# A change to a kernel

A Trainium2 kernel in Tile for eight cores. Each change is traced through the code before it is run; then its result is given, and at the end why.

## The inputs

From the reference program:

~~~python
kernel_name = 'mk_flamingo_gated_d1_seqx_r2_b094e6'
~~~

The reference program's inputs, by name, type and shape, before any split over the cores:

~~~text
x: bfloat16 [2, 1024, 2048]
ctx_4096: bfloat16 [2, 2048, 2048]
g_xattn: bfloat16 [1]
g_ffn: bfloat16 [1]
L0_xattn_x1_scale: bfloat16 [1]
L0_xattn_x1_zp: bfloat16 [1]
L0_xattn_x2_scale: bfloat16 [1]
L0_xattn_x2_zp: bfloat16 [1]
L0_ffn_W_up: bfloat16 [2048, 2048]
L0_ffn_gate_w: bfloat16 [4, 2048]
L0_ffn_expert_bias: bfloat16 [4]
L0_ffn_lora_A: bfloat16 [4, 8, 2048]
L0_ffn_lora_B: bfloat16 [4, 2048, 8]
~~~

## The kernel

This version passes the check below.

~~~python
from contextlib import ExitStack
import concourse.bass as bass
import concourse.tile as tile
from concourse import mybir
from concourse.libnrt import (
    PhysicalAddress,
    get_dma_mask_from_physical,
    logical_to_physical_core_id,
)
F32 = mybir.dt.float32
F16 = mybir.dt.float16
BF = mybir.dt.bfloat16
ALU = mybir.AluOpType
ACTF = mybir.ActivationFunctionType
ENG = mybir.EngineType
GROUPS = [list(range(8))]
P = 128
D = 2048
ARMS = 512
SHIFT = 1024.0
def input_shard_spec():
    return {
        "x": ("core_a", ("core_b", "hbm"), None),
        "ctx_4096": ("core_a", None, None),
    }
def _core(arm, rank):
    lg = arm.logical - arm.logical % 8 + rank
    ph = logical_to_physical_core_id(lg, arm.node_id_4, trn_type="TRN2")
    return ph, PhysicalAddress.from_phys(ph, node_id=arm.node_id_4)
def _bits(m):
    return bin(m).count("1")
def kernel(tc: tile.TileContext, ins: dict, outs: list) -> None:
    nc = tc.nc
    V, A, G, T, S = nc.vector, nc.scalar, nc.gpsimd, nc.tensor, nc.sync
    out = outs[0]
    x_in = ins["x"].rearrange("b (t p) d -> p (b t) d", p=P)
    c_in = ins["ctx_4096"].rearrange("b (i p) d -> p (b i) d", p=P)
    out_v = out.rearrange("b (r t p) o -> p (b r) t o", t=2, p=P)
    with ExitStack() as es:
        es.enter_context(
            tc.manual_schedule(engines={ENG.PE, ENG.DVE, ENG.Activation, ENG.Pool, ENG.SP})
        )
        const = es.enter_context(tc.tile_pool(name="const", bufs=1))
        work = es.enter_context(tc.tile_pool(name="work", bufs=1))
        psA = es.enter_context(tc.tile_pool(name="psA", bufs=4, space=bass.MemoryType.PSUM))
        psB = es.enter_context(tc.tile_pool(name="psB", bufs=4, space=bass.MemoryType.PSUM))
        sh = es.enter_context(tc.tile_pool(name="sh", bufs=1))
        stage = es.enter_context(tc.tile_pool(name="stage", bufs=1))
        K4 = 4096
        WARM = 32
        wpool = es.enter_context(tc.tile_pool(name="wt", bufs=1))
        def pa(shape, dt):
            return psA.tile(shape, dt, tag="pa", name="pa")
        def pb(shape, dt):
            return psB.tile(shape, dt, tag="pb", name="pb")
        sc2 = const.tile([P, 2], BF, name="sc2")
        sc1 = const.tile([P, 2], BF, name="sc1")
        scg = const.tile([P, 2], BF, name="scg")
        eb = const.tile([P, 4], BF, name="eb")
        q2ctx = ExitStack()
        q2pool = q2ctx.enter_context(tc.tile_pool(name="q2", bufs=1))
        cx = [q2pool.tile([P, D], BF, name=f"c{k}") for k in range(16)]
        cq = [c[:].bitcast(F16) for c in cx]
        xt = [sh.tile([P, D], BF, name=f"x{t}", offset=(4 + t) * K4) for t in range(2)]
        a_nat = const.tile([P, D], BF, name="a_nat")
        lb_nat = const.tile([P, 4, P], BF, name="lb_nat")
        def scalar_load(tile_, k, n):
            G.dma_start(out=tile_[:, k : k + 1], in_=ins[n][:].partition_broadcast(P))
        scalar_load(sc1, 0, "L0_xattn_x1_scale")
        scalar_load(sc1, 1, "L0_xattn_x1_zp")
        scalar_load(sc2, 0, "L0_xattn_x2_scale")
        scalar_load(sc2, 1, "L0_xattn_x2_zp")
        eps, junk1 = const.tile([P, 1], F32, name="eps"), const.tile([P, 1], F32, name="junk1")
        warm = const.tile([P, P], BF, name="warm")
        V.memset(eps[:], 1e-5)
        A.activation(junk1[:], eps[:], ACTF.Sqrt)
        for n in range(4):
            S.dma_start(out=xt[0][:, n * 512 : n * 512 + 512], in_=x_in[:, 0, n * 512 : n * 512 + 512])
        for n in range(2):
            S.dma_start(out=xt[1][:, n * 1024 : n * 1024 + 1024], in_=x_in[:, 1, n * 1024 : n * 1024 + 1024])
        S.dma_start(out=a_nat[0:32, :], in_=ins["L0_ffn_lora_A"].rearrange("e r h -> (e r) h"))
        S.dma_start(out=a_nat[32:36, :], in_=ins["L0_ffn_gate_w"][:, :])
        for n in range(2):
            S.dma_start(out=cx[0][:, n * 1024 : n * 1024 + 1024], in_=c_in[:, 0, n * 1024 : n * 1024 + 1024])
        for k in (1, 2, 3):
            S.dma_start(out=cx[k][:], in_=c_in[:, k, :])
        for k, n in enumerate(("g_xattn", "g_ffn")):
            S.dma_start(out=scg[:, k : k + 1], in_=ins[n][:].partition_broadcast(P))
        for k in (4, 5, 6):
            S.dma_start(out=cx[k][:], in_=c_in[:, k, :])
        idb = const.tile([P, P], BF, name="idb")
        idh = const.tile([P, P], F16, name="idh")
        for idt in (idb, idh):
            G.memset(idt[:], 0.0)
            G.affine_select(
                out=idt[:], in_=idt[:], compare_op=ALU.not_equal, fill=1.0, base=0,
                pattern=[[-1, P]], channel_multiplier=1,
            )
        lbT = const.tile([P, 512], BF, name="lbT")
        zm = [const.tile([P, P], BF, name=f"zm{t}") for t in range(2)]
        inv = const.tile([P, 2], F32, name="inv")
        zz = const.tile([P, 2], F32, name="zz")
        nz1 = const.tile([P, 1], F32, name="nz1")
        nz2 = const.tile([P, 1], F32, name="nz2")
        th = const.tile([P, 2], F32, name="th")
        cs = const.tile([P, 1], F32, name="cs")
        cxs = const.tile([P, 1], F32, name="cxs")
        czz = const.tile([P, 1], F32, name="czz")
        cfs = th[:, 1:2]
        qx = [stage.tile([P, D], F16, name=f"qx{t}") for t in range(2)]
        q1T = work.tile([P, 16, 2 * P], F16, name="q1T")
        xp = [sh.tile([P, D], F32, name="xp0", offset=0), work.tile([P, D], F32, name="xp1")]
        wtm = [wpool.tile([P, 16, P], BF, name=f"wtm{p}") for p in range(2)]
        wta = [wpool.tile([P, 8, 16 * P], BF, name=f"wta{p}") for p in range(2)]
        AT = const.tile([P, 16, 36], BF, name="AT")
        ccA = ExitStack()
        def send_w():
            G.tensor_tensor(hold[:], wtm[0][:, 15, 0:1], wtm[1][:, 15, 0:1], ALU.add)
            cc = ccA.enter_context(
                tc.collective(replica_groups=GROUPS, sems=10, shared_outs=[w[:] for w in wta])
            )
            for arm in tc.SwitchCoreId([ENG.Pool], n=ARMS):
                me = arm.logical % 8
                def end(p, slot, d, sem):
                    _, at = _core(arm, me ^ d)
                    return bass.Dst(wta[p][:, slot, :], rid=at.rid, pnc=at.pnc, write_sem=sem.sem)
                cross = get_dma_mask_from_physical(arm.pa.phys, _core(arm, me ^ 4)[0])
                assert _bits(cross) == 8
                def send(transfers):
                    cc.remote_dma_fused(
                        [bass.RemoteDMATransfer(dma_engine_mask=m, srcs=[src], dsts=dsts) for m, src, dsts in transfers]
                    )
                def own(p):
                    near, far = cc.sems[5 * p : 5 * p + 2]
                    src = wtm[p][:].rearrange("p a b -> p (a b)")
                    to_near = [end(p, me, d, near) for d in (0, 1, 2)]
                    to_far = (cross, src, [end(p, me, 4, far)])
                    send([(0xFFFF, src, to_near)])
                    send([to_far])
                def relay_far(p):
                    far, pair, die = cc.sems[5 * p + 1 : 5 * p + 4]
                    cc.wait_inc(far, 8, acquire=[wta[p][:, me ^ 4, :]])
                    send([(0xFFFF, wta[p][:, me ^ 4, :], [end(p, me ^ 4, 1, pair), end(p, me ^ 4, 2, die)])])
                def relay_near(p):
                    near, _, pair = cc.sems[5 * p : 5 * p + 3]
                    cc.wait_inc(near, 48, acquire=[wta[p][:, me ^ d, :] for d in (0, 1, 2)])
                    send([(0xFFFF, wta[p][:, me ^ 2, :], [end(p, me ^ 2, 1, pair)])])
                    cc.wait_inc(pair, 32, acquire=[wta[p][:, me ^ d, :] for d in (3, 5)])
                def last(p):
                    die, pair2 = cc.sems[5 * p + 3 : 5 * p + 5]
                    cc.wait_inc(die, 16, acquire=[wta[p][:, me ^ 6, :]])
                    send([(0xFFFF, wta[p][:, me ^ 6, :], [end(p, me ^ 6, 1, pair2)])])
                    cc.wait_inc(pair2, 16, acquire=[wta[p][:, me ^ 7, :]])
                G.tensor_copy(hold[:], cx[14][:, 0:1])
                own(0)
                relay_far(0)
                relay_near(0)
                last(0)
                own(1)
                relay_far(1)
                relay_near(1)
                last(1)
        def quant_a(k, eng=V, sl=slice(0, D)):
            if eng is not A:
                eng.tensor_scalar(cq[k][:, sl], cx[k][:, sl], inv[:, 1:2], zz[:, 1:2], ALU.mult, ALU.add)
            else:
                A.activation(cq[k][:, sl], cx[k][:, sl], ACTF.Identity, bias=zz[:, 1:2], scale=inv[:, 1:2])
        halves = (slice(0, 1024), slice(1024, D))
        def quant_b(k, sl=slice(0, D), eng=V):
            eng.tensor_scalar(cq[k][:, sl], cq[k][:, sl], SHIFT, SHIFT + 255.0, ALU.max, ALU.min)
        def load_c(k):
            V.memset(cx[k][:, 0:2], 0.0)
            S.dma_start(out=cx[k][:], in_=c_in[:, k, :])
        def small(name, w=1):
            return const.tile([P, w], F32, name=name)
        sta = [const.tile([P, 4, 6], F32, name=f"sta{t}") for t in range(2)]
        stb = [const.tile([P, 4, 6], F32, name=f"stb{t}") for t in range(2)]
        def stat(st, src, n):
            V.bn_stats(st[:, n, :], src[:, n * 512 : (n + 1) * 512])
        def rstd(st, tag):
            mv, rs = small(f"mv{tag}", 2), small(f"rs{tag}")
            V.bn_aggr(mv[:], st[:].rearrange("p a b -> p (a b)"))
            sd = small(f"sd{tag}")
            A.activation(sd[:], mv[:, 1:2], ACTF.Sqrt, bias=eps[:])
            return mv, sd, rs
        def ln_coef(t):
            mv, sd, nm, a1, b1 = (small(f"{n}a{t}", w) for n, w in (("mv", 2), ("sd", 1), ("nm", 1), ("a1", 1), ("b1", 1)))
            V.bn_aggr(mv[:], sta[t][:].rearrange("p a b -> p (a b)"))
            A.activation(sd[:], mv[:, 1:2], ACTF.Sqrt, bias=epss[:], scale=ssq[:])
            V.tensor_scalar(nm[:], mv[:, 0:1], -1.0, None, ALU.mult)
            return sd, nm, a1, b1
        def ln_coef2(t, co, between):
            sd, nm, a1, b1 = co
            V.reciprocal(a1[:], sd[:])
            between()
            V.tensor_scalar(b1[:], nm[:], a1[:], zz[:, 0:1], ALU.mult, ALU.add)
        def ln_quant(t, co, lo, hi, step):
            a1, b1 = co[2:]
            sl = slice(lo * 512, hi * 512)
            if step == 0:
                V.tensor_scalar(qx[t][:, sl], xt[t][:, sl], a1[:], b1[:], ALU.mult, ALU.add)
            else:
                V.tensor_scalar(qx[t][:, sl], qx[t][:, sl], SHIFT, SHIFT + 255.0, ALU.max, ALU.min)
        def q_transpose(pt, t, lo, hi, at=0, evict=True):
            n = 4 * (hi - lo)
            for r in range(n):
                kc = 4 * lo + r
                T.transpose(pt[:, at + r, :], qx[t][:, kc * P : (kc + 1) * P], idh[:])
            if evict:
                evict_q(pt, t, lo, hi, at)
            return pt, t, lo, hi, at
        def evict_q(pt, t, lo, hi, at):
            A.activation(
                q1T[:, 4 * lo : 4 * hi, t * P : (t + 1) * P], pt[:, at : at + 4 * (hi - lo), :], ACTF.Identity, bias=nz1[:]
            )
        def x_prime_a(t):
            rsum = small(f"rsum{t}")
            A.activation(xp[t][:], qx[t][:], ACTF.Identity, bias=nz1[:], accum_out=rsum[:])
            return rsum
        def x_prime_b(t, rsum):
            nb = small(f"nb{t}")
            V.tensor_scalar(nb[:], rsum[:], czz[:], None, ALU.mult)
            return nb
        def x_prime_c(t, nb):
            A.activation(xp[t][:], xt[t][:], ACTF.Identity, bias=nb[:])
        accp = [pa, pb]
        acc = [[None] * 4, [None] * 4]
        def mm1(t, n, k):
            if k == 0:
                acc[t][n] = accp[t]([P, 512], F32)
            T.matmul(
                acc[t][n][:], q1T[:, k, t * P : (t + 1) * P], cq[k][:, n * 512 : (n + 1) * 512],
                start=(k == 0), stop=(k == 15),
            )
        def mm1_row(t, k):
            for n in range(4):
                mm1(t, n, k)
        hold = const.tile([P, 1], BF, name="hold")
        ssq, epss = small("ssq"), small("epss")
        wu = pb([P, 4, P], F32)
        def keep_warm(n):
            for k in range(n):
                T.matmul(wu[:, k % 4, :], warm[:], warm[:], start=True, stop=True)
        for n in range(3):
            stat(sta[0], xt[0], n)
            if n == 0:
                V.memset(warm[:], 0.0)
                keep_warm(WARM)
        G.tensor_tensor(ssq[:], sc1[:, 0:1], sc1[:, 0:1], ALU.mult)
        G.tensor_scalar(epss[:], ssq[:], 1e-5, None, ALU.mult)
        G.tensor_scalar(zz[:, 0:1], sc1[:, 1:2], SHIFT, None, ALU.add)
        G.tensor_scalar(nz1[:], zz[:, 0:1], -1.0, None, ALU.mult)
        stat(sta[0], xt[0], 3)
        co0 = ln_coef(0)
        V.reciprocal(inv[:, 1:2], sc2[:, 0:1])
        stat(sta[1], xt[1], 0)
        G.tensor_scalar(zz[:, 1:2], sc2[:, 1:2], SHIFT, None, ALU.add)
        ln_coef2(0, co0, lambda: None)
        quant_a(0, A, halves[0])
        quant_a(0, G, halves[1])
        G.tensor_tensor(cs[:], sc1[:, 0:1], sc2[:, 0:1], ALU.mult)
        G.tensor_scalar(nz2[:], zz[:, 1:2], -1.0, None, ALU.mult)
        wts = const.tile([P, 4], F32, name="wts")
        for e in range(4):
            G.memset(wts[:, e : e + 1], float(4 - e))
        def mm1_012(k):
            for n in range(3):
                mm1(1, n, k)
        def pq(n):
            return pb([P, n, P], F16)
        ln_quant(0, co0, 0, 1, 0)
        ln_quant(0, co0, 0, 1, 1)
        q_transpose(pq(4), 0, 0, 1)
        stat(sta[1], xt[1], 1)
        pt_ = pa([P, 16, 64], BF)
        for hc in range(16):
            T.transpose(pt_[:, hc, 0:36], a_nat[0:36, hc * P : (hc + 1) * P], idb[0:36, 0:36])
        A.copy(AT[:], pt_[:, :, 0:36])
        quant_b(0, halves[0])
        stat(sta[1], xt[1], 2)
        quant_b(0, halves[1])
        mm1_row(0, 0)
        keep_warm(1)
        quant_a(1, G, slice(768, D))
        quant_a(1, A, slice(0, 768))
        stat(sta[1], xt[1], 3)
        co1 = ln_coef(1)
        quant_b(1, slice(0, 768))
        ln_coef2(1, co1, lambda: quant_b(1, slice(768, D)))
        mm1_row(0, 1)
        quant_a(2, G, halves[1])
        quant_a(2, A, halves[0])
        ln_quant(1, co1, 0, 1, 0)
        quant_b(2, halves[0])
        ln_quant(1, co1, 0, 1, 1)
        q_transpose(pq(4), 1, 0, 1)
        mm1(0, 0, 2)
        mm1(0, 1, 2)
        quant_a(3, G)
        quant_b(2, halves[1])
        load_c(7)
        load_c(8)
        mm1(0, 2, 2)
        mm1(0, 3, 2)
        ln_quant(0, co0, 1, 4, 0)
        ln_quant(0, co0, 1, 4, 1)
        quant_b(3)
        A.activation(th[:], scg[:], ACTF.Tanh)
        A.activation(junk1[:], eps[:], ACTF.Sqrt)
        ptx = pq(8)
        for k in range(3):
            mm1_012(k)
        q_transpose(ptx, 0, 1, 3)
        ln_quant(1, co1, 1, 4, 0)
        ln_quant(1, co1, 1, 4, 1)
        mm1_row(0, 3)
        mm1_012(3)
        late = q_transpose(ptx, 1, 1, 2, evict=False)
        q_transpose(ptx, 0, 3, 4, 4)
        evict_q(*late)
        quant_a(4, G)
        quant_b(4)
        load_c(9)
        for arm in tc.SwitchCoreId([ENG.SP], n=ARMS):
            for p in range(2):
                r0 = p * 1024 + arm.logical % 8 * P
                S.dma_start_transpose(out=wtm[p][:], in_=ins["L0_ffn_W_up"][r0 : r0 + P, :])
        mm1_row(0, 4)
        quant_a(5)
        quant_b(5)
        load_c(10)
        mm1_row(0, 5)
        q_transpose(ptx, 1, 2, 4)
        mm1_012(4)
        mm1_012(5)
        for k in range(6):
            mm1(1, 3, k)
        rsum = [x_prime_a(t) for t in range(2)]
        LAST = 10
        on_pool = (6, 8, 10)
        for k in range(6, 17):
            if k < 16:
                if k == 14:
                    send_w()
                if k < 15:
                    quant_a(k, G if k in on_pool else A if k == 12 else V)
                else:
                    for sl in halves:
                        quant_a(k, V, sl)
                        quant_b(k, sl)
            if 6 < k < 15:
                quant_b(k - 1)
                if 9 < k + 4 < 16:
                    load_c(k + 4)
            if k == 14:
                quant_b(k)
            if k == 10:
                V.tensor_scalar(cxs[:], th[:, 0:1], cs[:], None, ALU.mult)
                V.tensor_scalar(czz[:], cxs[:], nz2[:], None, ALU.mult)
            if k == 11:
                nb = [x_prime_b(t, rsum[t]) for t in range(2)]
            if k == 13:
                x_prime_c(0, nb[0])
            if k == 15:
                x_prime_c(1, nb[1])
        for k in range(6, LAST):
            mm1_row(0, k)
            mm1_row(1, k)
        x1 = xp
        h = [q[:].bitcast(BF) for q in qx]
        hT = [sh.tile([P, 16, P], BF, name=f"hT{t}", offset=(2 + t) * K4) for t in range(2)]
        def evict1(t, n):
            sl = slice(n * 512, (n + 1) * 512)
            V.scalar_tensor_tensor(x1[t][:, sl], acc[t][n][:], cxs[:], xp[t][:, sl], ALU.mult, ALU.add)
            if n > 0:
                stat(stb[t], x1[t], n - 1)
            if n == 3:
                stat(stb[t], x1[t], 3)
        def ln2(t):
            mv, sd, rs = rstd(stb[t], f"b{t}")
            V.reciprocal(rs[:], sd[:])
            nm = small(f"nmb{t}")
            V.tensor_scalar(nm[:], mv[:, 0:1], rs[:], -1.0, ALU.mult, ALU.mult)
            for n in range(4):
                sl = slice(n * 512, (n + 1) * 512)
                if n % 2 == 0:
                    A.activation(h[t][:, sl], x1[t][:, sl], ACTF.Identity, bias=nm[:], scale=rs[:])
                else:
                    V.tensor_scalar(h[t][:, sl], x1[t][:, sl], rs[:], nm[:], ALU.mult, ALU.add)
        def h_transpose(t, half):
            pt = pa([P, 8, P], BF)
            for k in range(8):
                hc = 8 * half + k
                T.transpose(pt[:, k, :], h[t][:, hc * P : (hc + 1) * P], idb[:])
            dst = hT[t][:, 8 * half : 8 * half + 8, :]
            if half == 0:
                A.copy(dst[:, 0:4, :], pt[:, 0:4, :])
                A.copy(dst[:, 4:8, :], pt[:, 4:8, :])
            else:
                V.tensor_copy(dst, pt[:])
        zT = [const.tile([P, P], BF, name=f"zT{t}") for t in range(2)]
        def gate(t):
            pg = pa([P, 36], F32)
            for hc in range(16):
                T.matmul(pg[:], hT[t][:, hc, :], AT[:, hc, :], start=(hc == 0), stop=(hc == 15))
            lg, mx, wm, wx, oh = (
                small(f"lg{t}", 4), small(f"mx{t}"), small(f"wm{t}", 4), small(f"wx{t}"), small(f"oh{t}", 4)
            )
            V.tensor_tensor(lg[:], pg[:, 32:36], eb[:], ALU.add)
            V.tensor_reduce(mx[:], lg[:], mybir.AxisListType.X, ALU.max)
            V.scalar_tensor_tensor(wm[:], lg[:], mx[:], wts[:], ALU.is_equal, ALU.mult)
            V.tensor_reduce(wx[:], wm[:], mybir.AxisListType.X, ALU.max)
            V.tensor_scalar(oh[:], wm[:], wx[:], None, ALU.is_equal)
            V.tensor_tensor(
                zm[t][:].rearrange("p (j e r) -> p j e r", j=4, e=4),
                pg[:, 0:32].rearrange("p (e r) -> p e r", e=4).unsqueeze(1).broadcast_to([P, 4, 4, 8]),
                oh[:].unsqueeze(1).unsqueeze(3).broadcast_to([P, 4, 4, 8]),
                ALU.mult,
            )
        def z_transpose(t):
            pz = pa([P, P], BF)
            T.transpose(pz[:], zm[t][:], idb[:])
            A.copy(zT[t][:], pz[:])
        def lb_transpose():
            for o in range(1):
                V.transpose(
                    lbT[:].rearrange("q (p o) -> q o p", o=16),
                    lb_nat[:].rearrange("p e (o r) -> p o e r", r=8),
                )
        for k in range(LAST, 14):
            mm1_row(0, k)
        for n in range(4):
            for k in (14, 15):
                mm1(0, n, k)
            evict1(0, n)
            if n == 1:
                V.memset(eb[:], 0.0)
                V.memset(lb_nat[:, :, 0:2], 0.0)
                S.dma_start(out=eb[:], in_=ins["L0_ffn_expert_bias"][:].partition_broadcast(P))
                S.dma_start(out=lb_nat[:], in_=ins["L0_ffn_lora_B"].rearrange("e (p o) r -> p e (o r)", p=P))
        ln2(0)
        lb_transpose()
        for k in range(LAST, 14):
            mm1_row(1, k)
        def mm1_end(n):
            for k in (14, 15):
                mm1(1, n, k)
        mm1_end(0)
        evict1(1, 0)
        mm1_end(1)
        mm1_end(2)
        h_transpose(0, 0)
        mm1_end(3)
        h_transpose(0, 1)
        for n in range(1, 4):
            evict1(1, n)
        ccA.close()
        q2ctx.close()
        pieces = [(0, b, 2) for b in (0, 2, 4, 6)] + [(1, b, 1) for b in (0, 2, 4, 1, 3, 6, 5, 7)]
        def parts_of(k):
            return {len(pieces) - 1: [(0, 3), (3, 6), (6, 8)], len(pieces) - 2: [(0, 6), (6, 8)]}.get(k, [(0, 8)])
        gpool = es.enter_context(tc.tile_pool(name="gather", bufs=1))
        ga = [gpool.tile([P, 8, w * 256], BF, name=f"ga{k}") for k, (_, _, w) in enumerate(pieces)]
        ccB = ExitStack()
        cb = ccB.enter_context(
            tc.collective(replica_groups=GROUPS, sems=sum(len(parts_of(k)) for k in range(len(pieces))), shared_outs=[g[:] for g in ga])
        )
        po = {}
        def slot(k):
            t, b, w = pieces[k]
            c = b % 2 * 256
            return po[t, b // 2][:, c : c + w * 256]
        def bank(t, j, pool):
            po[t, j] = pool([P, 512], F32)
        def lora(t):
            for j in range(4):
                sl = slice(32 * j, 32 * j + 32)
                T.matmul(
                    po[t, j][:], zT[t][sl, :], lbT[sl, :],
                    start=(t, j) not in begun, stop=True,
                )
        begun = set()
        def base(k, lora_last=False, lo=0, hi=16):
            t, b, w = pieces[k]
            o = slot(k).rearrange("q (a b) -> q a b", a=2 * w)
            r = b % 4 * 2
            for hc in range(lo, hi):
                rhs = wta[b // 4][:].rearrange("q r (k o) -> q r k o", k=16)[:, r : r + 2 * w, hc, :]
                T.matmul(
                    o, hT[t][:, hc, :], rhs, start=lora_last and hc == 0, stop=not lora_last and hc == 15,
                    skip_group_check=not lora_last,
                )
            if lora_last:
                begun.add((t, b // 2))
        def finish(k):
            t, b, w = pieces[k]
            sl = slice(b * 256, (b + w) * 256)
            V.scalar_tensor_tensor(ga[k][:, 0, :], slot(k), cfs, x1[t][:, sl], ALU.mult, ALU.add)
            for arm in tc.SwitchCoreId([ENG.Pool], n=ARMS):
                me = arm.logical % 8
                ph, at = _core(arm, 0)
                parts = parts_of(k)
                sems = cb.sems[sum(len(parts_of(i)) for i in range(k)) :]
                if me == 0:
                    if k == 0:
                        cb.wait_entry_barrier(synchronizes=[g[:, 1:8, :] for g in ga])
                    for i, (lo, hi) in enumerate(parts):
                        lo = max(lo, 1)
                        total = sum(_bits(get_dma_mask_from_physical(_core(arm, r)[0], ph)) for r in range(lo, hi))
                        cb.wait_inc(sems[i], total, acquire=[ga[k][:, lo:hi, :]])
                else:
                    i = next(i for i, (lo, hi) in enumerate(parts) if lo <= me < hi)
                    cb.remote_dma(
                        ga[k][:, me, :], ga[k][:, 0, :], remote_sem=sems[i], pid=at.pnc, routing_id=at.rid,
                        dma_engine_mask=get_dma_mask_from_physical(arm.pa.phys, ph),
                    )
            for arm in tc.SwitchCoreId([ENG.SP], n=ARMS):
                if arm.logical % 8 == 0:
                    for lo, hi in parts:
                        S.dma_start(out=out_v[:, lo:hi, t, sl], in_=ga[k][:, lo:hi, :])
        for j in range(4):
            bank(0, j, pb)
        base(0, True)
        gate(0)
        ln2(1)
        base(1, True, 0, 12)
        z_transpose(0)
        base(1, True, 12, 16)
        lora(0)
        finish(0)
        finish(1)
        h_transpose(1, 0)
        h_transpose(1, 1)
        base(2)
        finish(2)
        gate(1)
        base(3, False, 0, 12)
        z_transpose(1)
        base(3, False, 12, 16)
        finish(3)
        for j in range(4):
            bank(1, j, pb if j < 3 else pa)
        lora(1)
        for k in range(4, len(pieces)):
            base(k)
            finish(k)
        ccB.close()
~~~

## The check

Each version is built for the chip and then run in the instruction-level simulator with its race detector on. The run must end, and the outputs must be finite and agree with the reference within bounds. A version can fail by a data race, a semaphore race, a deadlock, NaN or inf, wrong values, a read of memory that it has not written, or a refusal by the build. The simulator fills memory that was never written with NaN and refuses most reads of bytes that still belong to an earlier tile. Tile gives a tile its slot at its first write; tiles of one tag take their slots in the order in which the code first writes them, while other ready work may be reordered; a deadlock over slots is found when the kernel is built. The race detector takes semaphore waits and drains, with what follows from them, as order. Queue order serves between TensorE's matmuls and transposes, except in the row-tile case below; on another engine it does not order a compute instruction's write after an earlier compute instruction's read, whatever the distance. It also counts as data races, when nothing orders them, two engines on one PSUM bank and 32-partition quadrant, reads included; two matmuls from different row tiles of one tiling mode into one bank and quadrant; and two Pool instructions in which different Q7 cores both read or both write the same 16 partitions, the cores being counted from each operand's start partition. A wait on an engine's compute instruction covers its earlier compute instructions. Most reads of SBUF or PSUM bytes last written under another tensor's name are refused, padding included.

## Change 1, to the kernel above

~~~diff
--- before.py
+++ after.py
@@ -110,12 +110,13 @@
         qx = [stage.tile([P, D], F16, name=f"qx{t}") for t in range(2)]
         q1T = work.tile([P, 16, 2 * P], F16, name="q1T")
         xp = [sh.tile([P, D], F32, name="xp0", offset=0), work.tile([P, D], F32, name="xp1")]
-        wtm = [wpool.tile([P, 16, P], BF, name=f"wtm{p}") for p in range(2)]
         wta = [wpool.tile([P, 8, 16 * P], BF, name=f"wta{p}") for p in range(2)]
         AT = const.tile([P, 16, 36], BF, name="AT")
+        def own_slot(p, me):
+            return wta[p][:, me, :].rearrange("q (k o) -> q k o", k=16)
         ccA = ExitStack()
         def send_w():
-            G.tensor_tensor(hold[:], wtm[0][:, 15, 0:1], wtm[1][:, 15, 0:1], ALU.add)
+            G.tensor_tensor(hold[:], wta[0][:, 0, 0:1], wta[1][:, 0, 0:1], ALU.add)
             cc = ccA.enter_context(
                 tc.collective(replica_groups=GROUPS, sems=10, shared_outs=[w[:] for w in wta])
             )
@@ -132,8 +133,8 @@
                     )
                 def own(p):
                     near, far = cc.sems[5 * p : 5 * p + 2]
-                    src = wtm[p][:].rearrange("p a b -> p (a b)")
-                    to_near = [end(p, me, d, near) for d in (0, 1, 2)]
+                    src = wta[p][:, me, :]
+                    to_near = [end(p, me, d, near) for d in (1, 2)]
                     to_far = (cross, src, [end(p, me, 4, far)])
                     send([(0xFFFF, src, to_near)])
                     send([to_far])
@@ -143,7 +144,7 @@
                     send([(0xFFFF, wta[p][:, me ^ 4, :], [end(p, me ^ 4, 1, pair), end(p, me ^ 4, 2, die)])])
                 def relay_near(p):
                     near, _, pair = cc.sems[5 * p : 5 * p + 3]
-                    cc.wait_inc(near, 48, acquire=[wta[p][:, me ^ d, :] for d in (0, 1, 2)])
+                    cc.wait_inc(near, 32, acquire=[wta[p][:, me ^ d, :] for d in (1, 2)])
                     send([(0xFFFF, wta[p][:, me ^ 2, :], [end(p, me ^ 2, 1, pair)])])
                     cc.wait_inc(pair, 32, acquire=[wta[p][:, me ^ d, :] for d in (3, 5)])
                 def last(p):
@@ -324,7 +325,7 @@
         for arm in tc.SwitchCoreId([ENG.SP], n=ARMS):
             for p in range(2):
                 r0 = p * 1024 + arm.logical % 8 * P
-                S.dma_start_transpose(out=wtm[p][:], in_=ins["L0_ffn_W_up"][r0 : r0 + P, :])
+                S.dma_start_transpose(out=own_slot(p, arm.logical % 8), in_=ins["L0_ffn_W_up"][r0 : r0 + P, :])
         mm1_row(0, 4)
         quant_a(5)
         quant_b(5)
~~~

### Trace

1. The diff, hunk by hunk.
 - Allocation: `wtm` (two tiles `[P, 16, P]` BF, 4 KiB per partition each) leaves `wpool`. `own_slot(p, me)` is a `[P, 16, 128]` view of `wta[p][:, me, :]`.
 - `send_w`: the Pool add into `hold` now reads `wta[0][:, 0, 0:1]` and `wta[1][:, 0, 0:1]` in place of `wtm[0][:, 15, 0:1]` and `wtm[1][:, 15, 0:1]`.
 - `own`: `src` becomes `wta[p][:, me, :]`, and the self destination, distance 0, goes.
 - `relay_near`: the `near` wait falls from 48 to 32, and the acquire list loses distance 0.
 - SP arm: `dma_start_transpose` writes `own_slot(p, arm.logical % 8)`.

2. Shape and legality of the transpose destination. `wta[p]` is `[P, 8, 2048]` BF. Slot `me` is 2048 contiguous elements, 4096 bytes, at byte 4096·me of the row. The rearrange `"q (k o) -> q k o"` with k=16 gives `[128, 16, 128]`, the shape of the old `wtm[p][:]`. Dim 0 steps one partition and the later dims stay inside the row. The type is 2-byte, the destination is SBUF, and the issuer is SP. Relative to the start of `wta`, the slot starts at a multiple of 32 bytes for me = 0, 3 and 7 (0, 12288, 28672). The operand keeps its form.

3. Space. The pool loses 8 KiB per partition and gains nothing, so no sum is needed.

4. Semaphore counts for `near`. Before, `to_near` had distances 0, 1, 2 with mask 0xFFFF, so a core received 16 each from itself, me^1 and me^2, 48 in all. Now `to_near = [end(p, me, d, near) for d in (1, 2)]`, so it receives 16 from me^1 and 16 from me^2, which is 32. The wait is `cc.wait_inc(near, 32, ...)`. For p=0 the semaphores are sems 0 to 4; for p=1, sems 5 to 9. They do not overlap, and no other line increments `near`. Count and wait agree.

5. The other counts. `far`: `cross` has 8 bits by the assert, and the wait is 8. `pair`: core me^1 relays slot (me^1)^4 = me^5 and slot (me^1)^2 = me^3, 16 each, against the wait of 32. `die`: core me^2 sends slot (me^2)^4 = me^6, 16. `pair2`: core me^1 sends slot (me^1)^6 = me^7, 16. For me=0 the slots filled are 1, 2, 4, 3, 5, 6, 7, with 0 from the transpose. For me=5, the arrivals are 4, 7, 1, 6, 0, 3, 2, with 5 local. All eight are complete on each core.

6. Does a remote write land on the slot being sent or locally transposed? A destination slot carries the sender's index or a relayed index; step 5 shows the arrivals at core me to be me^1 through me^7, never me^0. The self write is gone. Slot `me` therefore has one writer, the local transpose, and its readers are `own` and the later `base` matmuls, which read under the same name `wta`. That suspicion closes on the destination list `(1, 2)`.

7. Can `own` read slot `me` before the transpose lands? Source and destination of the two instructions are the same bytes of the same tile on the same core: SP writes `own_slot(p, arm.logical % 8)` and Pool's DMA reads `wta[p][:, me, :]`. This is a read after write that the tile access history sees. A locally produced slot of a shared output is also sent without an acquire in `finish`: `cb.remote_dma(ga[k][:, me, :], ga[k][:, 0, :], ...)`. There the local write comes after the collective opens, whereas here it comes before. How the collective treats an earlier local write is not shown, and the verdict does not rest on it.

8. The crossbar transpose against remote writes. The Trainium skill, in its page on debugging hangs, warns that transposes must be kept apart from remote writes touching the core. Previously the Pool add read both `wtm` tiles, written by both transposes, so Pool waited for both before opening the collective. The new add names `wta[0]` and `wta[1]`, but only slot 0. On the core with me=0 it overlaps both transposes. For me=3 the transpose writes elements 6144 to 8191 of the row and the add reads element 0, so there is no real overlap. Whether the wait is still emitted there depends on how accesses in different arms are merged, which is not printed. The more direct question is what the add reads.

9. Who writes `wta[p][:, 0, 0:1]` before the add? The writers of `wta` are the SP transpose, into slot `arm.logical % 8`, and remote sends by `own`, `relay_far`, `relay_near` and `last`. The add is the first line of `send_w`, ahead of `tc.collective(...)` and of every send in Pool's program order. `send_w()` is called once, at k == 14.
 - Core me=0: SP wrote slot 0 for p=0 and p=1. The add reads loaded weights.
 - Core me=1: SP wrote slot 1, bytes 4096 to 8191 of the row. Slot 0 arrives only from core 0's `own`, inside the collective.
 - Core me=3: slot 0 is me^3, relayed through `pair`, later still.
 - Core me=7: slot 0 is me^7, the very last arrival, on `pair2`.
 So on seven of the eight cores the add reads bytes that the core has not written.

10. Could a remote write reach slot 0 before the add? That would need core 0 to write core 1's `wta` before core 1 opens the collective that shares it. If it did, it would be unordered with the add. In either case no printed line makes the bytes valid. For core 7, the arrival needs relays through other cores' waits, and its final relay is sent by core 6 in `last`.

11. Could something else have filled slot 0? No `memset` of `wta` is printed. `wta` has its own pool, `wpool`, with `bufs=1`, and no earlier tile of that pool remains after `wtm` is removed. Slot 0 on cores 1 to 7 is thus memory never written, which the simulator fills with NaN.

12. Is the read harmless because its result is discarded? `G.tensor_copy(hold[:], cx[14][:, 0:1])` overwrites `hold` after the collective opens, and no matmul or output reads `hold`. The final values would be unaffected. The check, however, names a read of memory that the version has not written as a failure in its own right, so the discarded result does not excuse the operand. The old operand was safe on every core because `wtm[p]` was written whole, at fixed indices, in every arm.

13. Forecast. Counts, shapes and the slot map hold up. The certain fault is the Pool add on slot 0: the transposed slot depends on the core while the read index is the constant 0, so cores 1 to 7 read unwritten bytes before any exchange. A possible weaker ordering of transposes and collective ranks below it. The failure should appear as a read of never-written memory, with a NaN in `hold` as the alternative form of the same fault.

Verdict before the run: it reads memory that it has not written, or goes out of bounds (chance of passing: 9 in 100).

### Result

The version read memory that it had not written, or went out of bounds.

~~~text
concourse.bass_interp.WorkerFailure: Worker process crashed during simulation: 2 (exit code 1), 3 (exit code 1), 4 (exit code 1), 5 (exit code 1), 6 (exit code 1), 7 (exit code 1), 8 (exit code 1)
Worker 2 raised RuntimeError: Attempt to read data for sbuf tensor wta0_197 (id: 51) accessed memory that's uninitialized
(The other workers' errors are in this exception's `raised`, and on stderr.)
~~~

## Trying a fix

Step 9 found this fault: worker 2's message names wta0_197 (id 51), the add's first operand, slot 0, and workers 3 to 8 crashed too. A repair can read each core's own slot, and so wait for both transposes before the collective opens, with the add in its own arm.

~~~diff
--- before.py
+++ after.py
@@ -117,5 +117,7 @@
         ccA = ExitStack()
         def send_w():
-            G.tensor_tensor(hold[:], wta[0][:, 0, 0:1], wta[1][:, 0, 0:1], ALU.add)
+            for arm in tc.SwitchCoreId([ENG.Pool], n=ARMS):
+                me = arm.logical % 8
+                G.tensor_tensor(hold[:], wta[0][:, me, 0:1], wta[1][:, me, 0:1], ALU.add)
             cc = ccA.enter_context(
                 tc.collective(replica_groups=GROUPS, sems=10, shared_outs=[w[:] for w in wta])
~~~

Each arm now adds elements of slot me of both wta tiles, the bytes that its own SP transposes wrote, so no unwritten byte is read and Pool waits for both transposes before tc.collective. Counts and space stay as they were. The remaining risk is how the collective treats slot me, written locally before it opens, when own sends it and base reads it without an acquire; the first fault may have hidden a race there. Chance of passing: 77 in 100.

The patched version passed the check.

The pass confirms in the simulator that the core-dependent index mends the read, and that sending slot `me` from a write made before the collective opens is accepted; the patched version was not run on a chip. It cures the fault and keeps all of the change, with one small add per arm. That the add's place before `tc.collective` is needed was not tested alone. The message names the tensor, not the slot or the instruction. That the faulting read is the add's is borne out by the pass, since the patch changes that read alone.

## Why change 1 failed

Most reads are valid only where their bytes have already been written in the memory of the core that executes them, by that core or by an arrival that the read waits for, whether or not the result is used. Slots other than `me` are filled only through the collective, and the add precedes that. In the first passing kernel the fixed index was safe because `wtm[p][:]` was written whole on every core.

On a chip the garbage itself is harmless: `G.tensor_copy(hold[:], cx[14][:, 0:1])` overwrites `hold`. Whether the wrong index would also lose the wait that keeps transposes ahead of the remote writes, a hang risk in the Trainium skill's hang page, was not run and is not settled by the printed code.

The trace in hindsight. Step 9 decided it, and step 12 rightly refused to excuse a discarded read. Step 6 leaves out one reader of slot `me`: the add, on the core with me=0.

Steps 4 to 6 are supported by the patched version, which keeps the 32 count, the seven arrivals and the in-place slot. The doubt of step 7, a local write before the collective opens, is settled for the simulator by that pass. The merging question in step 8 rested on unprinted behaviour and remains open.

To carry over. When a buffer written whole on every core is replaced by a slot chosen by core number, check every remaining read with a constant index, dummy ordering reads included: before the other slots have arrived it can follow the core-dependent slot, and otherwise the slot that it names should have been written by that core or by an arrival that the read waits for.
